# A change to a kernel

A Trainium2 kernel in Tile. Each change is traced through the code before it is run; then its result is given, and at the end why.

## The inputs

From the reference program:

~~~python
kernel_name = 'mk_cond_seq_d2_seqx_r2_ed7e4c'
~~~

The reference program's inputs, by name, type and shape:

~~~text
x: float32 [128, 128, 1024]
itok_B_1_2: int32 [128]
L0_cond_W_down: float32 [3, 1024, 512]
L0_cond_b_down: float32 [3, 512]
L0_cond_W_up: float32 [3, 512, 1024]
L0_cond_b_up: float32 [3, 1024]
L0_cond_gamma: float32 [3, 1024]
L0_cond_beta: float32 [3, 1024]
L1_cond_W_down: float32 [3, 1024, 512]
L1_cond_b_down: float32 [3, 512]
L1_cond_W_up: float32 [3, 512, 1024]
L1_cond_b_up: float32 [3, 1024]
L1_cond_ln_w: float32 [3, 1024]
L1_cond_ln_b: float32 [3, 1024]
~~~

## The kernel

This version passes the check below. Lines that stand in the diff are not repeated here, as marked.

~~~python
import heapq
import itertools
from contextlib import ExitStack
import concourse.bass as bass
import concourse.tile as tile
from concourse import mybir
from concourse.bass import ds, ts
from concourse._compat import with_exitstack
F32 = mybir.dt.float32
I32 = mybir.dt.int32
AF = mybir.ActivationFunctionType
ALU = mybir.AluOpType
ENG = mybir.EngineType
AX = mybir.AxisListType
IN_ORDER = mybir.DependencyInfo(mybir.DependencyClass.NoSync, mybir.DependencyReason.DATA)
P = 128
SQ = 32
NQ = P // SQ
LN_EPS = 1e-05
@with_exitstack
def kernel_body(
    ctx: ExitStack,
    tc: tile.TileContext,
    x: bass.AP,
    itok: bass.AP,
    layers: list,
    out: bass.AP,
):
    nc = tc.nc
    B, S, H = x.shape
    R, _, K = layers[0][0].shape
# ... lines 32 to 38 stand in the diff
    work = ctx.enter_context(tc.tile_pool(name="work", bufs=2))
    small = ctx.enter_context(tc.tile_pool(name="small", bufs=3))
    psum = ctx.enter_context(tc.tile_pool(name="psum", bufs=2, space=bass.MemoryType.PSUM))
    dram = ctx.enter_context(tc.tile_pool(name="mid", bufs=1, space=bass.MemoryType.DRAM))
    NI = NPAIR + 1
    hd = [dram.tile([2, S, K], F32, tag=f"hd{n}", name=f"hd{n}") for n in range(NI)]
    mid = [dram.tile([2, S, H], F32, tag=f"mid{n}", name=f"mid{n}") for n in range(NI)]
# ... lines 46 to 74 stand in the diff
        return t
    def bias_table(v, tag):
        n = v.shape[1] // 2
        t = table(v, tag)
# ... lines 79 to 218 stand in the diff
            engines=engines,
            min_val=0,
# ... lines 221 to 231 stand in the diff
        for s, src in enumerate(srcs):
            n = src.shape[-1] // NQ
            for q in range(NQ):
                nc.sync.dma_start(
                    t[s][ts(q, SQ)], src[:, ts(q, n)].rearrange("(a t) c -> t a c", t=SQ)
                )
    def x_of(layer, n, engine):
        if layer:
            return [mid[n][s] for s in range(2)]
        return [x[ds(i, 1)].rearrange("o s h -> (o s) h") for i in samples(n, engine)]
    def winograd_sums(dst, a):
        half = a.shape[2] // 2
        a11, a12, a21, a22 = (a[:, i, ts(k, half)] for i in range(2) for k in range(2))
        nc.gpsimd.tensor_tensor(dst[:, 1], a11, a21, ALU.subtract)
        nc.gpsimd.tensor_tensor(a21, a21, a22, ALU.add)
        nc.gpsimd.tensor_tensor(dst[:, 0], a21, a11, ALU.subtract)
        nc.gpsimd.tensor_tensor(dst[:, 2], a12, dst[:, 0], ALU.subtract)
    def product(ps, a, w, r, cols, start=False):
        n = a.shape[1]
        for j in range(n):
# ... lines 252 to 258 stand in the diff
            )
    BANKS = {"b": 3, "a": 2, "e": 3}
    def bank(t, tag):
        return psum.tile([P, 512], F32, tag=t, name=f"{t}{tag}", bufs=BANKS[t])
    def seeded(t, tag, bias, r, cols):
        ps = bank(t, tag)
        k = "be".index(t)
# ... lines 266 to 324 stand in the diff
            self.xq = [
                flat("q", 4, f"xq{self.tag}_{s}", H).rearrange("p (a c) -> p a c", a=NQ)
                for s in range(2)
            ]
            quartered(self.xq, x_of(self.layer, self.n, ENG.SP))
        def load_rest(self):
            pass
        def prepare(self):
            self.a = flat("t", 3, "xT" + self.tag).rearrange("p (s j c) -> p s j c", s=2, c=P)
            for s in range(2):
                nc.vector.transpose(
                    self.a[:, s].rearrange("p j (a t) -> p j a t", t=SQ),
                    self.xq[s].rearrange("p a (j i) -> p j a i", i=SQ),
                )
            self.sums = None
            if self.n < NPAIR:
                self.sums = flat("s", 3, "S" + self.tag, 1792)[:, 0:1536].rearrange(
# ... lines 342 to 350 stand in the diff
            return self.h[:, s, ts(k, K // 2)]
        def begin(self, s, k, ps):
            nc.scalar.copy(self.part(s, k), ps[:, 0 : K // 2])
        def end(self, s, k, ps):
            y = self.part(s, k)
            nc.vector.tensor_tensor(y, ps[:, 0 : K // 2], y, ALU.add)
            nc.scalar.activation(y, y, AF.Gelu)
        def whole(self, s, k, ps):
            nc.scalar.activation(self.part(s, k), ps[:, 0 : K // 2], AF.Gelu)
        def finish(self):
            at = 12.5
            return [(at, lambda: nc.scalar.dma_start(hd[self.n].rearrange("s p n -> p s n"), self.h))]
# ... lines 363 to 369 stand in the diff
            self.hq = flat("q", 4, "hq" + self.tag, H).rearrange(
                "p (s a c) -> p s a c", s=2, a=NQ
            )
            quartered([self.hq[:, s] for s in range(2)], [hd[self.n][s] for s in range(2)])
        def load_rest(self):
            self.x = flat("t", 3, "x" + self.tag).rearrange("p (s n) -> p s n", s=2)
            for s, src in enumerate(x_of(self.layer, self.n, ENG.SP)):
                nc.sync.dma_start(self.x[:, s], src)
        def prepare(self):
            both = flat("s", 3, "hT" + self.tag, 1792)
            self.a = both[:, 0:1024].rearrange("p (s j c) -> p s j c", s=2, c=P)
            for s in range(2):
                nc.vector.transpose(
                    self.a[:, s].rearrange("p j (a t) -> p j a t", t=SQ),
                    self.hq[:, s].rearrange("p a (j i) -> p j a i", i=SQ),
                )
            self.sums = None
# ... lines 387 to 393 stand in the diff
        def part(self, s, k):
            return self.x[:, s, ts(k, H // 2)]
        def begin(self, s, k, ps):
            y = self.part(s, k)
            nc.vector.tensor_tensor(y, ps, y, ALU.add)
        def end(self, s, k, ps):
            y = self.part(s, k)
            nc.vector.scalar_tensor_tensor(
                y, ps, 1.0, y, ALU.mult, ALU.add, accum_out=self.stat[:, s, k : k + 1]
            )
        whole = end
# ... lines 405 to 411 stand in the diff
                    "p o n -> p (o n)"
                )
                def squares(s=s, box=box, one=one):
                    part, box["m"], box["v"] = one("part"), one("mean"), one("var")
                    nc.scalar.mul(part, self.stat[:, s], -1.0 / H)
                    m, v = box["m"][:, 0:1], box["v"][:, 0:1]
                    nc.scalar.activation(m, part[:, 0:1], AF.Identity, bias=part[:, 1:2])
                    box["o"] = flat("q", 4, f"o{self.tag}_{s}", H)
                    nc.scalar.activation(box["o"], self.x[:, s], AF.Square, bias=m, accum_out=v)
                    nc.scalar.activation(v, v, AF.Identity, bias=eps, scale=1.0 / H)
                    nc.gpsimd.tensor_tensor(v, v, mhalf[:, 0:1], ALU.pow)
                def scaled(s=s, box=box, row=row):
                    nc.vector.scalar_tensor_tensor(
                        box["o"], self.x[:, s], box["m"][:, 0:1], row(self.ph.gamma), ALU.add, ALU.mult
                    )
                def stored(s=s, box=box, row=row):
                    o, v = box["o"], box["v"][:, 0:1]
                    if s == 0:
                        nc.scalar.mul(o, o, v)
                        nc.gpsimd.tensor_tensor(o, o, row(self.ph.beta), ALU.add)
                    else:
                        nc.vector.scalar_tensor_tensor(o, o, v, row(self.ph.beta), ALU.mult, ALU.add)
                    if self.layer == 0:
                        dst = mid[self.n][s]
                    else:
                        i = reg(perm, 2 * self.n + s, [ENG.SP], B - 1)
                        dst = out[ds(i, 1)].rearrange("o s h -> (o s) h")
                    nc.sync.dma_start(dst, o)
                steps += [(t, squares), (t + 1.3, scaled), (t + 3.1, stored)]
            return steps
    SLOTS = 7
    events = []
# ... lines 444 to 479 stand in the diff
                item = box["item"]
                item.prepare()
                for time, step in item.products() + item.finish():
                    at(base + time, step)
            at(base + (-7.2 if ph is phases[2] and m < 3 else kind.PREPARE), go)
        if k + 1 < len(phases):
            nxt = phases[k + 1]
            if nxt.up:
                at(base - 2 * SLOTS, lambda nxt=nxt: nxt.load_bias("bu"))
                at(base - 2 * SLOTS + 3, nxt.set_bias)
                at(base - 2 * SLOTS, nxt.load_gamma)
                at(base + 2 * SLOTS - 1, nxt.load_beta)
            else:
                at(base + 1.6, lambda nxt=nxt: nxt.load_bias("bu"))
# ... lines 494 to 517 stand in the diff
            issued[i.engine] = i
_INS = [
    "x", "itok_B_1_2",
    "L0_cond_W_down", "L0_cond_b_down", "L0_cond_W_up", "L0_cond_b_up", "L0_cond_gamma", "L0_cond_beta",
    "L1_cond_W_down", "L1_cond_b_down", "L1_cond_W_up", "L1_cond_b_up", "L1_cond_ln_w", "L1_cond_ln_b",
]
def kernel(**inputs):
    import numpy as _np
    import concourse.bacc as _bacc
    import concourse.tile as _tile
    from concourse import mybir as _mybir
    from concourse.bass_utils import run_bass_kernel_spmd as _run
    nc = _bacc.Bacc("TRN2", target_bir_lowering=False, num_devices=1)
    arrays, args = {}, []
    for name in _INS:
        a = _np.ascontiguousarray(inputs[name])
        arrays[f"in_{name}_dram"] = a
        args.append(nc.dram_tensor(f"in_{name}_dram", a.shape, _mybir.dt.from_np(a.dtype), kind="ExternalInput").ap())
    shape = inputs["x"].shape
    out = nc.dram_tensor("out_0_dram", shape, F32, kind="ExternalOutput").ap()
    with _tile.TileContext(nc) as tc:
        kernel_body(tc, args[0], args[1], [args[2:8], args[8:14]], out)
    r = _run(nc, [arrays], core_ids=[0])
    return r.results[0]["out_0_dram"]
~~~

## The check

Each version is built for the chip and then run in the instruction-level simulator with its race detector on. The run must end, and the outputs must be finite and agree with the reference within bounds. A version can fail by a data race, a semaphore race, a deadlock, NaN or inf, wrong values, a read of memory that it has not written, or a refusal by the build. The simulator fills memory that was never written with NaN and refuses most reads of bytes that still belong to an earlier tile. Tile gives a tile its slot at its first write; tiles of one tag take their slots in the order in which the code first writes them, while other ready work may be reordered; a deadlock over slots is found when the kernel is built. The race detector takes semaphore waits and drains, with what follows from them, as order. Queue order serves between TensorE's matmuls and transposes, except in the row-tile case below; on another engine it does not order a compute instruction's write after an earlier compute instruction's read, whatever the distance. It also counts as data races, when nothing orders them, two engines on one PSUM bank and 32-partition quadrant, reads included; two matmuls from different row tiles of one tiling mode into one bank and quadrant; and two Pool instructions in which different Q7 cores both read or both write the same 16 partitions, the cores being counted from each operand's start partition. A wait on an engine's compute instruction covers its earlier compute instructions. Most reads of SBUF or PSUM bytes last written under another tensor's name are refused, padding included.

## Change 1, to the kernel above

~~~diff
--- before.py
+++ after.py
@@ -32,7 +32,6 @@
     assert S == P and B == P and H == 2 * K and R == 3
     NPAIR = (B - R + 1) // 2
     W = H
-    FIRST = ["B11", "B21", "T3", "B22", "T1", "T2", "T4"]
     ORDER = ["B11", "B21", "T2", "T1", "T3", "B22", "T4"]
     const = ctx.enter_context(tc.tile_pool(name="const", bufs=1))
     wpool = ctx.enter_context(tc.tile_pool(name="weights", bufs=1))
@@ -46,29 +45,26 @@
     scratch = {
         (layer, up): {
             t: dram.tile([P, R, W], F32, tag=f"{t}_{layer}{up}", name=f"{t}_{layer}{up}")
-            for t in ("T1", "T2", "T3", "T4")
+            for t in ORDER
         }
         for layer in range(2)
         for up in (0, 1)
     }
     def flat(tag, bufs, name, size=2048):
         return work.tile([P, size], F32, tag=tag, name=name, bufs=bufs)
-    def block_rows(layer, up, name, q, r):
-        w = layers[layer][2 if up else 0]
-        rows, cols = w.shape[1] // NQ, w.shape[2] // 2
-        k, n = int(name[1]) - 1, int(name[2]) - 1
-        src = w[r, ds(q * rows + k * rows // 2, rows // 2), ts(n, cols)]
-        return src.rearrange("(j i) c -> i j c", i=SQ)
-    def load_block(dst, layer, up, name, roles):
-        cols = layers[layer][2 if up else 0].shape[2] // 2
-        for q in range(NQ):
-            for k, r in enumerate(roles):
-                nc.sync.dma_start(
-                    dst[ts(q, SQ), k].rearrange("p (j c) -> p j c", c=cols),
-                    block_rows(layer, up, name, q, r),
-                )
-    def weight_tile(name):
-        return wpool.tile([P, R, W], F32, tag="w", name=name, bufs=8)
+    NSLOT = 8
+    wall = wpool.tile([P, NSLOT, R * W], F32, name="wall")
+    class Block:
+        def __init__(self, slot):
+            self.slot = slot
+            self.v = wall[:, slot].rearrange("p (r n) -> p r n", n=W)
+        def rhs(self, r, j, cols):
+            return self.v[:, ds(r, 1), ts(j, cols)]
+    class Half:
+        def __init__(self, v, half):
+            self.v, self.half = v, half
+        def rhs(self, r, j, cols):
+            return self.v[:, ds(r, 1), j, self.half]
     def table(v, tag):
         t = wpool.tile([P, R, H], F32, tag=tag, name=tag)[:, :, 0 : v.shape[1]]
         nc.scalar.dma_start(t, v.rearrange("(o r) n -> o r n", o=1).to_broadcast((P, R, v.shape[1])))
@@ -79,140 +75,175 @@
         def subtract():
             nc.vector.tensor_tensor(t[:, :, n:], t[:, :, n:], t[:, :, 0:n], ALU.subtract)
         return t, subtract
-    def first_weights():
-        t = {}
-        for name in ("B11", "B21", "B12", "B22"):
-            t[name] = weight_tile(name + "_00")
-            load_block(t[name], 0, 0, name, range(R))
-        return t
-    def first_sums(t):
-        for name in ("T1", "T2", "T4"):
-            t[name] = weight_tile(name + "_00")
+    rows_of = [
+        wall[:, 2 * k : 2 * k + 2]
+        .rearrange("p k n -> p (k n)")
+        .rearrange("p (r j h c) -> p r j h c", r=R, h=2, c=K // 2)
+        for k in range(2)
+    ]
+    def load_rows(k):
+        w = layers[0][0]
         for r in range(R):
-            nc.vector.tensor_tensor(t["T1"][:, r], t["B12"][:, r], t["B11"][:, r], ALU.subtract)
-            nc.vector.tensor_tensor(t["T2"][:, r], t["B22"][:, r], t["T1"][:, r], ALU.subtract)
+            for q in range(NQ):
+                src = w[r, ds(q * H // NQ + k * P, P), :].rearrange("(j i) c -> i j c", i=SQ)
+                nc.scalar.dma_start(
+                    rows_of[k][ts(q, SQ), r].rearrange("p j h c -> p j (h c)"), src
+                )
+    first_weights = {
+        "B11": Half(rows_of[0], 0),
+        "B21": Half(rows_of[1], 0),
+        "B22": Half(rows_of[1], 1),
+        "T3": Half(rows_of[0], 1),
+        "T1": Block(4),
+        "T2": Block(5),
+        "T4": Block(6),
+    }
+    def first_sum(name):
+        b11, b12, b21, b22 = (rows_of[k][:, :, :, h] for k in range(2) for h in range(2))
+        t1, t2, t4 = (
+            first_weights[n].v.rearrange("p r (j c) -> p r j c", c=K // 2) for n in ("T1", "T2", "T4")
+        )
+        o, a, b = {
+            "T1": (t1, b12, b11),
+            "T2": (t2, b22, t1),
+            "T3": (b12, b22, b12),
+            "T4": (t4, b21, t2),
+        }[name]
         for r in range(R):
-            nc.vector.tensor_tensor(t["B12"][:, r], t["B22"][:, r], t["B12"][:, r], ALU.subtract)
-            nc.vector.tensor_tensor(t["T4"][:, r], t["B21"][:, r], t["T2"][:, r], ALU.subtract)
-        t["T3"] = t.pop("B12")
-    def load_later(layer, up, r):
-        u = wpool.tile([P, 3, W], F32, tag="bu", name="sums_u")
-        v = wpool.tile([P, 3, W], F32, tag="gamma", name="sums_v")
-        for k, name in enumerate(("B11", "B12", "B22")):
-            load_block(u[:, k : k + 1], layer, up, name, [r])
-        load_block(v[:, 0:1], layer, up, "B21", [r])
-        return u, v
-    def later_sums(layer, up, r, u, v):
-        nc.vector.tensor_tensor(v[:, 1], u[:, 1], u[:, 0], ALU.subtract)
-        nc.vector.tensor_tensor(v[:, 2], u[:, 2], v[:, 1], ALU.subtract)
-        nc.vector.tensor_tensor(u[:, 1], u[:, 2], u[:, 1], ALU.subtract)
-        nc.vector.tensor_tensor(v[:, 0], v[:, 0], v[:, 2], ALU.subtract)
-        for name, src in (("T1", v[:, 1]), ("T2", v[:, 2]), ("T3", u[:, 1]), ("T4", v[:, 0])):
-            nc.sync.dma_start(scratch[layer, up][name][:, r], src)
-    def load_weight(t, layer, up, name):
-        t[name] = weight_tile(f"{name}_{layer}{up}")
-        if name[0] == "B":
-            load_block(t[name], layer, up, name, range(R))
-        else:
-            nc.sync.dma_start(t[name], scratch[layer, up][name])
+            nc.vector.tensor_tensor(o[:, r], a[:, r], b[:, r], ALU.subtract)
+    class Sums:
+        def __init__(self, layer, up, k):
+            self.w = layers[layer][2 if up else 0]
+            self.cols = self.w.shape[2] // 2
+            self.to = {name: t[:, k] for name, t in scratch[layer, up].items()}
+            self.k = k
+        def rows(self, name, q):
+            rows = self.w.shape[1] // NQ
+            k, n = int(name[1]) - 1, int(name[2]) - 1
+            src = self.w[ds(self.r, 1), ds(q * rows + k * rows // 2, rows // 2), ts(n, self.cols)]
+            return src.rearrange("o (j i) c -> i (o j) c", i=SQ)
+        def form(self, t, q):
+            return t[ts(q, SQ)].rearrange("p (j c) -> p j c", c=self.cols)
+        def load(self):
+            self.r = reg(from_first, self.k, [ENG.SP], R - 1)
+            u = wpool.tile([P, R, H], F32, tag="bu", name="sums_u")
+            v = wpool.tile([P, R, H], F32, tag="gamma", name="sums_v")
+            self.B11, self.B12, self.B22 = (u[:, k] for k in range(3))
+            self.T1, self.T2, self.B21 = (v[:, k] for k in range(3))
+            for name in ("B11", "B12", "B22", "B21"):
+                for q in range(NQ):
+                    nc.sync.dma_start(self.form(getattr(self, name), q), self.rows(name, q))
+        def copy(self, name):
+            for q in range(NQ):
+                nc.sync.dma_start(self.form(self.to[name], q), self.rows(name, q))
+        def sum(self, name):
+            o, a, b = {
+                "T1": (self.T1, self.B12, self.B11),
+                "T2": (self.T2, self.B22, self.T1),
+                "T3": (self.B12, self.B22, self.B12),
+                "T4": (self.B21, self.B21, self.T2),
+            }[name]
+            nc.vector.tensor_tensor(o, a, b, ALU.subtract)
+        def store(self):
+            for name, t in (("T1", self.T1), ("T2", self.T2), ("T3", self.B12), ("T4", self.B21)):
+                nc.sync.dma_start(self.to[name], t)
+    class Phase:
+        def __init__(self, layer, up):
+            self.layer, self.up, self.weights = layer, up, {}
+            self.vectors = layers[layer][3:] if up else layers[layer][1:2]
+        def load_bias(self, tag):
+            self.next_bias, self.subtract = bias_table(self.vectors[0], tag)
+        def set_bias(self):
+            self.subtract()
+            self.bias = self.next_bias
+        def load_gamma(self):
+            self.gamma = table(self.vectors[1], "gamma")
+        def load_beta(self):
+            self.beta = table(self.vectors[2], "beta")
     area = flat("s", 3, "sorting", 1792)
     used = [0]
-    def f32(shape, name):
-        n = 1
-        for k in shape[1:]:
-            n *= k
+    def f32(n):
         piece = area[:, used[0] : used[0] + n]
         used[0] += n
         assert used[0] <= 1152
-        if len(shape) == 3:
-            piece = piece.rearrange("p (a b) -> p a b", b=shape[2])
         return piece
-    def clamped(raw, shape, name):
-        low = f32(shape, name)
-        nc.vector.tensor_scalar(low, raw, float(-R), float(R - 1), ALU.max, ALU.min)
-        wrap = f32(shape, name)
-        nc.vector.tensor_scalar(wrap, low, 0.0, float(R), ALU.is_lt, ALU.mult)
-        nc.vector.tensor_tensor(low, low, wrap, ALU.add)
-        return low
-    raw_row = const.tile([P, B], I32, name="raw_row")
-    nc.sync.dma_start(raw_row, itok.rearrange("(o b) -> o b", o=1).to_broadcast((P, B)))
-    raw_col = const.tile([P, 1], I32, name="raw_col")
-    nc.sync.dma_start(raw_col, itok.rearrange("(b o) -> b o", o=1))
-    weights = first_weights()
+    def counted(o, in0, scalar, op0, in1):
+        n = in0.shape[1]
+        nc.vector.scalar_tensor_tensor(
+            junk[:, 0:n], in0, scalar, in1, op0, ALU.mult, accum_out=o
+        )
+    raw = const.tile([P, B], I32, name="raw")
+    nc.sync.dma_start(raw, itok.rearrange("(o b) -> o b", o=1).to_broadcast((P, B)))
+    load_rows(0)
+    phases = [Phase(layer, up) for layer in range(2) for up in (0, 1)]
+    phases[0].load_bias("beta")
+    load_rows(1)
     iota_i = const.tile([P, B], I32, name="iota_i")
     nc.gpsimd.iota(iota_i, [[1, B]], base=0, channel_multiplier=0)
     iota_c = const.tile([P, 1], I32, name="iota_c")
     nc.gpsimd.iota(iota_c, [[0, 1]], base=0, channel_multiplier=1)
-    iota_row, iota_col = f32([P, B], "iota_row"), f32([P, 1], "iota_col")
-    nc.vector.tensor_copy(iota_row, iota_i)
-    nc.vector.tensor_copy(iota_col, iota_c)
-    mhalf = const.tile([P, 2], F32, name="mhalf")
-    nc.vector.memset(mhalf, -0.5)
-    eps = const.tile([P, 1], F32, name="eps")
-    nc.vector.memset(eps, LN_EPS)
-    role_row = clamped(raw_row, [P, B], "role_row")
-    role_col = clamped(raw_col, [P, 1], "role_col")
-    eq, lower = f32([P, B], "eq"), f32([P, B], "lower")
-    nc.vector.tensor_scalar(eq, role_row, role_col, None, ALU.is_equal)
-    nc.vector.tensor_scalar(lower, iota_row, iota_col, None, ALU.is_lt)
-    nc.vector.tensor_tensor(lower, lower, eq, ALU.mult)
-    rank = f32([P, 1], "rank")
-    nc.vector.tensor_reduce(rank, lower, AX.X, ALU.add)
-    count = f32([P, R], "count")
-    hit = f32([P, B], "hit")
-    for r in range(R):
-        nc.vector.tensor_scalar(hit, role_row, float(r), None, ALU.is_equal)
-        nc.vector.tensor_reduce(count[:, r : r + 1], hit, AX.X, ALU.add)
-    count_i = const.tile([P, R], I32, name="count_i")
-    nc.vector.tensor_copy(count_i, count)
-    odd_i = const.tile([P, R], I32, name="odd_i")
-    nc.vector.tensor_scalar(odd_i, count_i, 1, None, ALU.bitwise_and)
-    odd, even = f32([P, R], "odd"), f32([P, R], "even")
-    nc.vector.tensor_copy(odd, odd_i)
-    nc.vector.tensor_tensor(even, count, odd, ALU.subtract)
-    own = f32([P, 3], "own")
-    nc.vector.memset(own, 0.0)
-    pref = f32([P, R, 3], "pref")
-    nc.vector.memset(pref, 0.0)
-    sel = f32([P, R], "sel")
-    for r in range(R):
-        nc.vector.tensor_copy(pref[:, r, 0:1], even[:, r : r + 1])
-        if r:
-            nc.vector.tensor_tensor(
-                pref[:, r, 1:2], pref[:, r - 1, 1:2], even[:, r - 1 : r], ALU.add
-            )
-            nc.vector.tensor_tensor(
-                pref[:, r, 2:3], pref[:, r - 1, 2:3], odd[:, r - 1 : r], ALU.add
-            )
-        nc.vector.tensor_scalar(sel[:, r : r + 1], role_col, float(r), None, ALU.is_equal)
-        nc.vector.scalar_tensor_tensor(
-            own, pref[:, r], sel[:, r : r + 1], own, ALU.mult, ALU.add
-        )
-    slot, left, move = f32([P, 1], "slot"), f32([P, 1], "left"), f32([P, 1], "move")
-    nc.vector.tensor_tensor(slot, own[:, 1:2], rank, ALU.add)
-    nc.vector.tensor_tensor(left, rank, own[:, 0:1], ALU.is_ge)
-    nc.vector.scalar_tensor_tensor(
-        move, own[:, 2:3], float(B - R + 1), slot, ALU.add, ALU.subtract
-    )
-    nc.vector.scalar_tensor_tensor(slot, move, left, slot, ALU.mult, ALU.add)
-    onehot = f32([P, B], "onehot")
-    nc.vector.tensor_scalar(onehot, iota_row, slot, None, ALU.is_equal)
-    def gathered(col, name):
-        wide = f32([P, SQ], name + "_wide")
-        nc.vector.tensor_copy(wide, col.to_broadcast((P, SQ)))
-        ps = psum.tile([P, 512], F32, tag="a", name=name + "_ps", bufs=2)
-        nc.tensor.matmul(ps[0:SQ, 0:B], wide, onehot, start=True, stop=True)
-        t = const.tile([1, B], I32, name=name)
-        nc.vector.tensor_copy(t, ps[0:1, 0:B])
-        return t
     zero = area[:, 1152:1792]
     nc.gpsimd.memset(zero, 0.0)
     for t in ("b", "e"):
         for k in range(3):
             ps = psum.tile([P, 512], F32, tag=t, name=f"{t}_{k}", bufs=3)
             nc.tensor.matmul(ps, zero[:, 0:P], zero[:, P:640], start=True, stop=True)
-    perm = gathered(iota_col, "perm")
-    role = gathered(role_col, "role")
+    iota_row, iota_col, junk, ones = f32(B), f32(1), f32(B), f32(B)
+    lower, ident, wide = f32(B), f32(B), f32(SQ)
+    mhalf = const.tile([P, 2], F32, name="mhalf")
+    nc.vector.memset(mhalf, -0.5)
+    eps = const.tile([P, 1], F32, name="eps")
+    nc.vector.memset(eps, LN_EPS)
+    nc.vector.memset(ones, 1.0)
+    nc.vector.tensor_copy(iota_row, iota_i)
+    nc.vector.tensor_copy(iota_col, iota_c)
+    nc.vector.tensor_scalar(lower, iota_row, iota_col, None, ALU.is_lt)
+    nc.vector.tensor_scalar(ident, iota_row, iota_col, None, ALU.is_equal)
+    nc.vector.tensor_copy(wide, iota_col.to_broadcast((P, SQ)))
+    role_row, role_col = f32(B), f32(1)
+    nc.vector.tensor_scalar(role_row, raw, float(-R), float(R - 1), ALU.max, ALU.min)
+    nc.vector.tensor_scalar(junk, role_row, 0.0, float(R), ALU.is_lt, ALU.mult)
+    nc.vector.tensor_tensor(role_row, role_row, junk, ALU.add)
+    counted(role_col, role_row, 1.0, ALU.mult, ident)
+    rank, count, odd, even = f32(1), f32(R), f32(R), f32(R)
+    counted(rank, role_row, role_col, ALU.is_equal, lower)
+    for r in range(R):
+        counted(count[:, r : r + 1], role_row, float(r), ALU.is_equal, ones)
+    count_i = const.tile([P, R], I32, name="count_i")
+    nc.vector.tensor_copy(count_i, count)
+    nc.vector.tensor_scalar(count_i, count_i, 1, None, ALU.bitwise_and)
+    nc.vector.tensor_copy(odd, count_i)
+    nc.vector.tensor_tensor(even, count, odd, ALU.subtract)
+    base_, rest, own, slot, left, move = (f32(1) for _ in range(6))
+    counted(base_, iota_row[:, 0:R], role_col, ALU.is_lt, even)
+    counted(rest, iota_row[:, 0:R], role_col, ALU.is_lt, odd)
+    counted(own, iota_row[:, 0:R], role_col, ALU.is_equal, even)
+    nc.vector.tensor_tensor(slot, base_, rank, ALU.add)
+    nc.vector.tensor_tensor(left, rank, own, ALU.is_ge)
+    nc.vector.scalar_tensor_tensor(move, rest, float(B - R + 1), slot, ALU.add, ALU.subtract)
+    nc.vector.scalar_tensor_tensor(slot, move, left, slot, ALU.mult, ALU.add)
+    onehot = f32(B)
+    nc.vector.tensor_scalar(onehot, iota_row, slot, None, ALU.is_equal)
+    def gathered(name):
+        ps = psum.tile([P, 512], F32, tag="a", name=name + "_ps", bufs=2)
+        nc.tensor.matmul(ps[0:SQ, 0:B], wide, onehot, start=True, stop=True)
+        t = const.tile([1, B], I32, name=name)
+        nc.vector.tensor_copy(t, ps[0:1, 0:B])
+        return t, ps[0:1, 0:B]
+    perm, _ = gathered("perm")
+    nc.vector.tensor_copy(wide, role_col.to_broadcast((P, SQ)))
+    role, role_ps = gathered("role")
+    role_f, turn_f = ones[0:1], ident[0:1]
+    nc.vector.tensor_copy(role_f, role_ps)
+    nc.vector.tensor_scalar(turn_f, role_f, role_f[:, 0:1], None, ALU.subtract)
+    nc.vector.tensor_scalar(junk[0:1], turn_f, 0.0, float(R), ALU.is_lt, ALU.mult)
+    place = const.tile([1, B], I32, name="place")
+    nc.vector.tensor_tensor(place, turn_f, junk[0:1], ALU.add)
+    ahead = f32(R)[0:1]
+    nc.vector.tensor_scalar(ahead, iota_row[0:1, 0:R], role_f[:, 0:1], None, ALU.add)
+    nc.vector.tensor_scalar(junk[0:1, 0:R], ahead, float(R), float(-R), ALU.is_ge, ALU.mult)
+    from_first = const.tile([1, R], I32, name="from_first")
+    nc.vector.tensor_tensor(from_first, ahead, junk[0:1, 0:R], ALU.add)
     def reg(t, s, engines, top):
         return nc.values_load(
             t[0:1, s : s + 1],
@@ -221,11 +252,20 @@
             max_val=top,
             skip_runtime_bounds_check_because="computed on the chip, always in this range",
         )
-    def roles(n, engines):
+    def roles(n, engines, t):
         if n < NPAIR:
-            r = reg(role, 2 * n, engines, R - 1)
+            r = reg(t, 2 * n, engines, R - 1)
             return [r, r]
-        return [reg(role, 2 * n + s, engines, R - 1) for s in range(2)]
+        return [reg(t, 2 * n + s, engines, R - 1) for s in range(2)]
+    def set_roles(item, engines):
+        first = item.ph is phases[0]
+        item.rr = roles(item.n, engines + [ENG.PE] * first, role)
+        if first:
+            item.places = item.rr
+        elif item.first_of_phase:
+            item.places = [0, 0]
+        else:
+            item.places = roles(item.n, [ENG.PE], place)
     def samples(n, engine):
         return [reg(perm, 2 * n + s, [engine], B - 1) for s in range(2)]
     def quartered(t, srcs):
@@ -252,7 +292,7 @@
             nc.tensor.matmul(
                 ps[:, 0:cols],
                 a[:, j],
-                w[:, ds(r, 1), ts(j, cols)],
+                w.rhs(r, j, cols),
                 start=start and j == 0,
                 stop=j == n - 1,
                 skip_group_check=True,
@@ -266,59 +306,62 @@
         nc.scalar.copy(ps[:, 0:cols], bias[:, ds(r, 1), ts(k, cols)].rearrange("p o n -> p (o n)"))
         return ps
     def item_products(item, cols):
-        n, a, w, rr, sums = item.n, item.a, item.w, item.rr, item.sums
+        n, a, w, rr, sums = item.n, item.a, item.ph.weights, item.rr, item.sums
         half = a.shape[2] // 2
         A = lambda i, k: a[:, i, ts(k, half)]
         ps = {}
         seed = lambda t, key, r: ps.update({key: seeded(t, item.tag, item.ph.bias, r, cols)})
         if n < NPAIR:
-            r = rr[0]
+            r, place_ = rr[0], item.places[0]
             def s1():
-                product(ps["b"], A(0, 0), w["B11"], r, cols)
+                product(ps["b"], A(0, 0), w["B11"], place_, cols)
                 item.begin(0, 0, ps["b"])
             def s2():
                 ps["a"] = bank("a", item.tag)
-                product(ps["a"], A(0, 1), w["B21"], r, cols, True)
+                product(ps["a"], A(0, 1), w["B21"], place_, cols, True)
                 item.end(0, 0, ps["a"])
             def s3():
-                product(ps["b"], sums[:, 0], w["T2"], r, cols)
+                product(ps["b"], sums[:, 0], w["T2"], place_, cols)
                 item.begin(0, 1, ps["b"])
             def s4():
-                product(ps["e"], A(1, 0), w["T1"], r, cols)
+                product(ps["e"], A(1, 0), w["T1"], place_, cols)
                 item.begin(1, 1, ps["e"])
             def s5():
-                product(ps["b"], sums[:, 1], w["T3"], r, cols)
+                product(ps["b"], sums[:, 1], w["T3"], place_, cols)
                 item.end(1, 1, ps["b"])
             def s6():
-                product(ps["e"], sums[:, 2], w["B22"], r, cols)
+                product(ps["e"], sums[:, 2], w["B22"], place_, cols)
                 item.end(0, 1, ps["e"])
             def s7():
-                product(ps["b"], A(1, 1), w["T4"], r, cols)
+                product(ps["b"], A(1, 1), w["T4"], place_, cols)
                 item.whole(1, 0, ps["b"])
-            steps = [(2 * i, f) for i, f in enumerate((s1, s2, s3, s4, s5, s6, s7))]
-            return steps + [(item.SEED, lambda: seed("b", "b", r)), (1.5, lambda: seed("e", "e", r))]
-        def left_over(s):
-            r = rr[s]
-            def t1():
-                product(ps[s, "b"], A(s, 0), w["B11"], r, cols)
+            t1, t2 = (-4.9, -4.8) if item.early else (0, 2)
+            steps = [(t1, s1), (t2, s2)]
+            steps += [(2 * i, f) for i, f in enumerate((s3, s4, s5, s6, s7), 2)]
+            tb = -5.5 if item.early else item.SEED
+            return steps + [(tb, lambda: seed("b", "b", r)), (1.5, lambda: seed("e", "e", r))]
+        steps = []
+        for s in range(2):
+            r, place_ = rr[s], item.places[s]
+            def t1(s=s, place_=place_):
+                product(ps[s, "b"], A(s, 0), w["B11"], place_, cols)
                 item.begin(s, 1, ps[s, "b"])
-                product(ps[s, "b"], A(s, 1), w["B21"], r, cols)
+            def t2(s=s, place_=place_):
+                product(ps[s, "e"], A(s, 0), w["T1"], place_, cols)
+            def t3(s=s, place_=place_):
+                product(ps[s, "b"], A(s, 1), w["B21"], place_, cols)
                 item.whole(s, 0, ps[s, "b"])
-            def t2():
-                product(ps[s, "e"], A(s, 0), w["T1"], r, cols)
-                product(ps[s, "e"], A(s, 1), w["B22"], r, cols)
+            def t4(s=s, place_=place_):
+                product(ps[s, "e"], A(s, 1), w["B22"], place_, cols)
                 item.end(s, 1, ps[s, "e"])
-            return [
-                (6 * s + item.SEED, lambda: seed("b", (s, "b"), r)),
-                (6 * s - 1, lambda: seed("e", (s, "e"), r)),
-                (6 * s, t1),
-                (6 * s + 3, t2),
-            ]
-        return left_over(0) + left_over(1)
+            steps += [(1.75 * s + 3.5 * i, f) for i, f in enumerate((t1, t2, t3, t4))]
+            steps.append((2.5 * s - 4, lambda s=s, r=r: seed("b", (s, "b"), r)))
+            steps.append((1.5 * s + 0.5, lambda s=s, r=r: seed("e", (s, "e"), r)))
+        return steps
     class Down:
         LOAD, REST, PREPARE, SEED = -11.9, -11.8, -8.8, -4
         def __init__(self, ph, n):
-            self.ph, self.layer, self.n, self.w = ph, ph.layer, n, ph.weights
+            self.ph, self.layer, self.n = ph, ph.layer, n
             layer = ph.layer
             self.tag = f"d{layer}_{n}"
         def load(self):
@@ -342,9 +385,9 @@
                     "p (m j c) -> p m j c", m=3, c=P
                 )
                 winograd_sums(self.sums, self.a)
-            self.rr = roles(self.n, [ENG.PE, ENG.Activation])
+            set_roles(self, [ENG.Activation])
         def products(self):
-            return [(0 if self.n < NPAIR else -0.5, self.first)] + item_products(self, K // 2)
+            return [(-5 if self.early else -0.5, self.first)] + item_products(self, K // 2)
         def first(self):
             self.h = flat("h", 2, "h" + self.tag, K * 2).rearrange("p (s n) -> p s n", s=2)
         def part(self, s, k):
@@ -363,7 +406,7 @@
     class Up:
         LOAD, REST, PREPARE, SEED = -11.5, -7, -5.5, -4
         def __init__(self, ph, n):
-            self.ph, self.layer, self.n, self.w = ph, ph.layer, n, ph.weights
+            self.ph, self.layer, self.n = ph, ph.layer, n
             layer = ph.layer
             self.tag = f"u{layer}_{n}"
         def load(self):
@@ -387,7 +430,7 @@
             if self.n < NPAIR:
                 self.sums = both[:, 1024:1792].rearrange("p (m j c) -> p m j c", m=3, c=P)
                 winograd_sums(self.sums, self.a)
-            self.rr = roles(self.n, [ENG.PE, ENG.DVE, ENG.Pool, ENG.Activation])
+            set_roles(self, [ENG.DVE, ENG.Pool, ENG.Activation])
             self.stat = small.tile([P, 2, 2], F32, tag="stat", name="stat" + self.tag)
         def products(self):
             return item_products(self, H // 2)
@@ -405,7 +448,7 @@
         def finish(self):
             steps = []
             for s in range(2):
-                t = (10.4 if self.n < NPAIR else 6 * s + 3.4) if s == 0 else 12.4
+                t = (10.4, 12.4)[s] if self.n < NPAIR else (10.9, 12.65)[s]
                 one = lambda n: small.tile([P, 2], F32, tag=n, name=n + self.tag, bufs=6)
                 box = {}
                 row = lambda t, s=s: t[:, ds(self.rr[s], 1), :].rearrange(
@@ -444,36 +487,25 @@
     count_ = itertools.count()
     def at(time, step):
         heapq.heappush(events, (time, next(count_), step))
-    class Phase:
-        def __init__(self, layer, up):
-            self.layer, self.up, self.weights = layer, up, {}
-            self.vectors = layers[layer][3:] if up else layers[layer][1:2]
-        def load_bias(self, tag):
-            self.next_bias, self.subtract = bias_table(self.vectors[0], tag)
-        def set_bias(self):
-            self.subtract()
-            self.bias = self.next_bias
-        def load_gamma(self):
-            self.gamma = table(self.vectors[1], "gamma")
-        def load_beta(self):
-            self.beta = table(self.vectors[2], "beta")
-    phases = [Phase(layer, up) for layer in range(2) for up in (0, 1)]
-    phases[0].load_bias("beta")
+    phases[0].weights = first_weights
     phases[0].set_bias()
-    phases[0].weights = weights
-    first_sums(weights)
-    later = [(ph.layer, ph.up, r) for ph in phases[1:] for r in range(R)]
-    sequence = list(range(NPAIR // 2)) + [NPAIR] + list(range(NPAIR // 2, NPAIR))
+    later = [Sums(ph.layer, ph.up, k) for ph in phases[1:] for k in range(R)]
+    left_over_at = NPAIR // 2
+    sequence = list(range(left_over_at)) + [NPAIR] + list(range(left_over_at, NPAIR))
     for k, ph in enumerate(phases):
         for m, n in enumerate(sequence):
             base = SLOTS * (k * NI + m)
             box = {}
             kind = Up if ph.up else Down
             def load(box=box, ph=ph, n=n, kind=kind, m=m):
-                box["item"] = kind(ph, n)
+                item = box["item"] = kind(ph, n)
+                item.first_of_phase = m == 0
+                item.early = ph is phases[0] and m == 1
                 if ph is phases[2] and m == 0:
-                    box["item"].SEED = -0.6
-                box["item"].load()
+                    item.SEED = -0.6
+                if m == left_over_at + 1:
+                    item.SEED = -1.5
+                item.load()
             at(base + kind.LOAD, load)
             at(base + kind.REST, lambda box=box: box["item"].load_rest())
             def go(box=box, base=base):
@@ -494,24 +526,39 @@
                 at(base + 4.2, nxt.set_bias)
                 at(base + SLOTS * NI // 2, lambda nxt=nxt: nxt.load_bias("beta"))
                 at(base + SLOTS * NI // 2 + 3, nxt.set_bias)
-            names = FIRST if k == 0 else ORDER
-            for i, name in enumerate(ORDER):
-                free = 2 * ORDER.index(names[i - 1]) if i else -SLOTS
-                at(
-                    base + free + 0.75,
-                    lambda nxt=nxt, name=name: load_weight(nxt.weights, nxt.layer, nxt.up, name),
-                )
+            if k == 0:
+                places = [(7, -SLOTS), (5, 4), (4, 6), (0, 8), (1, 8), (2, 10), (3, 10)]
+                spare = 6
+            else:
+                slots = [spare] + [ph.weights[name].slot for name in ORDER]
+                places = [(slot, 2 * i - 2) for i, slot in enumerate(slots[:-1])]
+                places[0], spare = (slots[0], -SLOTS), slots[-1]
+            for name, (slot, free) in zip(ORDER, places):
+                nxt.weights[name] = block = Block(slot)
+                def load_part(k, to=block, src=scratch[nxt.layer, nxt.up][name]):
+                    nc.sync.dma_start(to.v[:, k], src[:, k])
+                at(base + free + 0.75, lambda f=load_part: f(0))
+                later_on = 0.8 if free < 0 else SLOTS + 0.75
+                for k_ in range(1, R):
+                    at(base + free + later_on, lambda f=load_part, k_=k_: f(k_))
     for i, job in enumerate(later):
-        uv = []
-        at(SLOTS * (4 + 2 * i) + 0.25, lambda job=job, uv=uv: uv.extend(load_later(*job)))
-        at(SLOTS * (5 + 2 * i) + 0.25, lambda job=job, uv=uv: later_sums(*job, *uv))
+        start = SLOTS * (3 + 3 * i)
+        at(start + 0.25, job.load)
+        for t, name in zip((2.25, 4.25, 6.25), ("B11", "B21", "B22")):
+            at(start + t, lambda job=job, name=name: job.copy(name))
+        for t, name in zip((7.3, 8.8, 10.6, 12.3), ("T1", "T2", "T3", "T4")):
+            at(start + t, lambda job=job, name=name: job.sum(name))
+        at(start + 16.25, job.store)
+    for t, name in zip((-9, 2.3, 4.1, 6.1), ("T1", "T2", "T3", "T4")):
+        at(t, lambda name=name: first_sum(name))
     issued = {}
     traced = nc.cur_bb.bb.instructions
+    done = 0
     while events:
-        step = heapq.heappop(events)[2]
-        before = len(traced)
-        step()
-        for i in traced[before:]:
+        heapq.heappop(events)[2]()
+        new = traced[done:]
+        done = len(traced)
+        for i in new:
             last = issued.get(i.engine)
             if last is not None:
                 tc.add_manual_dep(i, last.name, IN_ORDER, reason="order of the steps")
~~~

### Trace

1. Hunks in order, with H = W = 1024, K = 512, NPAIR = 63, NI = 64.
- `FIRST` is dropped.
- `scratch` gains B11, B21, B22; tag `w` becomes one tile `wall` [128, 8, 3072].
- `rows_of`, `load_rows`, `first_sum`, `Sums` (tags `bu`, `gamma`); sorting rewritten with `counted`; new tables `place`, `from_first`; zeroing matmuls move up.
- `set_roles` picks `places`.
- `product` calls `w.rhs`.
- Step times: early item, left-over item, seeds on banks `b`, `e`.
- `Down.first` moves to -0.5 or -5 (tag `h`).
- `Up` uses `set_roles`; left-over finish moves to 10.9, 12.65.
- Slot tables, `SEED` overrides, `Sums` schedule, `done = 0`.

2. Space. `wall` holds 8 × 12288 bytes, as the eight `w` slots did. `area` takes 128+1+128+128+128+128+32 = 673, +129 = 802, +10 = 812, +6 = 818, +128 = 946, +3 = 949, under the asserted 1152, where `zero` begins.

3. Do the first weights land as `Half` reads them? `rows_of[k]` has 6144 elements = 3 × j × 2 × 256, so j = 4. The source rows are q·256 + k·128, 128 of them, the old `q * rows + k * rows // 2`. All 512 columns fill `(h c)`, so (k, h) = (0,0), (0,1), (1,0), (1,1) are B11, B12, B21, B22, the order unpacked in `first_sum`. T1 is formed at -9, T2 at 2.3, T3 over `b12` at 4.1, T4 at 6.1. Item 0 reads T2 at 4, T1 at 6, T3 at 8, T4 at 12, each after its write. T1 is the only other reader of `b12` and precedes the overwrite.

4. Sorting. `role_col` sums `role_row * ident`, the diagonal. `rank` sums equal roles times `lower`. `base_` sums `even[i]` for i < role, `rest` does so over `odd`, and `own` picks `even[role]`; these are the old `pref` columns. Does `accum_out` add when op1 is `mult`? The Trainium skill does not say for VectorE; the printed lines treat it as a row sum, and this stays an open point. `junk` is written before each read, `ones` and `ident` are reused as `role_f` and `turn_f` after their last counting use, and both SBUF inputs of every instruction start at partition 0. The two readers of `role_ps` are both on VectorE, so no second reading engine meets that bank. `wide` is rewritten after the `perm` matmul read it, a dependency on one tile that Tile tracks.

5. Rotation. With role[0] = 2, `from_first` = 2, 0, 1 (sums 2, 3, 4, minus 3 from 3 up). `place` for roles 0, 1, 2 is 1, 2, 0, and part 1 holds role 0, part 2 role 1, as needed. `sequence[0]` is item 0, whose place is role[0] − role[0] = 0, matching `[0, 0]`. Biases, gamma and beta still use the unrotated `rr`, and phase 0 uses unrotated weights with `places = rr`.

6. `Sums`. Down: 128 rows, j = 4, 256 columns; up: 64 rows, j = 2, 512 columns; both fill 1024. The four subtractions equal the old ones, with B12 overwritten after T1 and B21 after T2 exists. Job i loads at 21(i+1) + 0.25 and stores at +16.25, before the next load takes `bu` and `gamma` at +21.25. The last stores at 205.25, well ahead of `load_bias("bu")` at 441 − 14. `copy` writes B11, B21, B22 and `store` writes T1 to T4 for parts 0 to 2, so all seven scratch tensors are full before any `load_part`.

7. Slots, phase 0 to 1, times relative to the last item (a pair, n = 62), which reads B11 at 0, B21 2, T2 4, T1 6, T3 8, B22 10, T4 12. Is a slot overwritten early? Slot 7 was unused. Slot 5 (T2) loads at 4.75, slot 4 (T1) at 6.75, slots 0 and 1 (B11, T3) at 8.75, slots 2 and 3 (B21, B22) at 10.75; slot 6 (T4) is left spare. Each load follows its last reader. The next item reads part 0 at 7, 9, 11, 13, 15, 17, 19 against loads at -6.25, 4.75, 6.75, 8.75, 8.75, 10.75, 10.75. Parts 1 and 2 load at -6.2, 11.75, 13.75, 15.75, 15.75, 17.75, 17.75; the second item reads at 14, 16, 18, 20, 22, 24, 26.

8. Phase 1 to 2: `slots` = [6, 7, 5, 4, 0, 1, 2, 3]. B21 takes 7 (old B11, read at 0) at 0.75, T2 takes 5 (old B21, read at 2) at 2.75, through T4 into 2 (old B22, read at 10) at 10.75; spare is 3. For phase 3, `slots` = [3, 6, 7, 5, 4, 0, 1, 2] repeats the pattern. Part 0 of T4 lands before 19 and its other parts at 17.75, before 26.

9. Banks `b` (3 slots). Early: item 0 holds -4 to 12, item 1 from 1.5, item 2 from 10; item 3 seeds at 17, after item 0 has freed. Left-over at 0: the two pairs before it end at -2 and 5. Its seed at -4 takes the third slot, that at -1.5 the one freed at -2. The next pair, `SEED = -1.5`, seeds at 5.5, after 5; the one after at 10, with a slot free since 7.

10. Banks `e` (3 slots): the previous pair holds -5.5 to 3, the left-over seeds come at 0.5 and 2, the next at 8.5, then 15.5 after 10.5. Never more than three are live. The seeds rely on set bits: the Trainium skill, "PSUM — Partial Sum Buffer", states that ScalarE writes leave the bits alone and that a matmul without the first flag adds where they are set. The six zeroing matmuls still cover 512 columns of each `b` and `e` slot, and `start=True` otherwise appears only on tag `a`.

11. Tag `h` (2 slots): item 0 from -0.5 to 12.5, item 1 from 2 to 19.5, item 2 from 13.5, item 3 from 20.5, each one unit after a release. Left-over: `end(s, 1)` comes at 10.5 and 12.25, after `begin` at 0 and 1.75 and `whole` at 7 and 8.75, and before the finishes at 12.5, or 10.9 and 12.65. Tag `q` around an up left-over: 9.5–15.5, 10.9–14, 12.65–15.75, next at 16.5, three live of four. Every step time lies after its `go` (-5.5 against -8.8; -4 against -5.5).

12. `done = 0` chains the preamble per engine too. The edges run in trace order, the direction of every data dependency, and the slot waits above point to earlier steps, so no cycle forms from these alone. What the block held before `kernel_body` is not printed.

13. No fault follows from the printed lines. The riskiest new access is `load_part` writing `wall` while the old phase still multiplies from it; the table `places = [(7, -SLOTS), (5, 4), (4, 6), (0, 8), ...]` with `+ 0.75` closes it. The open points are the sum under `accum_out` (wrong values), the build's handling of register-offset DRAM-to-DRAM copies and of the preamble edges (refusal). The version should pass.

Verdict before the run: it passes the check (chance of passing: 74 in 100).

### Result

The version passed the check. It also gave the right result on a Trainium2 chip.

## Why change 1 passed

A near version deadlocked:

~~~text
DeadlockException: Deadlock detected!
Tile bd0_63_2985 (needed by I-2986, InstTensorCopy from kernel.py::306) is waiting for a slot of tag 'b' of pool 'psum' (bufs=3); all of that tag's slots are held by bd0_29_2827, bd0_30_2906, bd0_63_2978.
Tile xqd0_34_0_3180 (needed by I-3188, InstDMACopy from kernel.py::275) is waiting for a slot of tag 'q' of pool 'work' (bufs=4); all of that tag's slots are held by xqd0_32_0_3031, xqd0_32_1_3032, xqd0_33_0_3106, xqd0_33_1_3107.
If the tiles on a line above must be live at the same time, raise bufs= for their tag or give some of them another tag.
  line 585, in kernel: with _tile.TileContext(nc) as tc:
~~~

From that version to this one:

~~~diff
--- before.py
+++ after.py
@@ -356,5 +356,5 @@
                 item.end(s, 1, ps[s, "e"])
             steps += [(1.75 * s + 3.5 * i, f) for i, f in enumerate((t1, t2, t3, t4))]
-            steps.append((1.75 * s - 4, lambda s=s, r=r: seed("b", (s, "b"), r)))
+            steps.append((2.5 * s - 4, lambda s=s, r=r: seed("b", (s, "b"), r)))
             steps.append((1.5 * s + 0.5, lambda s=s, r=r: seed("e", (s, "e"), r)))
         return steps
~~~

The place that the near version exposes is PSUM tag `b` (3 slots) at the left-over item `n = NPAIR` = 63, which needs two `b` banks. Times are relative to its base. Pairs 29 and 30 hold a slot each until `s7`, at -14 + 12 = -2 and -7 + 12 = 5. The first seed, at -4, takes the third slot. The second needs pair 29's.

Two rules decide the case. Tile assigns a slot at the first write, here the `nc.scalar.copy` in `seeded`. The code then chains each engine's instructions in step order with `tc.add_manual_dep(i, last.name, IN_ORDER, ...)`. In `Down`, pair 29's last reader is `whole`, an `nc.scalar.activation`, on the same engine, so the seed must be traced after it. `2.5 * s - 4` gives -1.5, after -2.

The near version's `1.75 * s - 4` gives -2.25. The copy waits for a slot, and the activation that would free one is chained behind the copy. The message shows this: `bd0_63_2985` waits while `bd0_29_2827`, `bd0_30_2906` and `bd0_63_2978` hold the three slots. The line on tag `q` is likely a consequence, the transposes that free `xqd0_32_0_3031` and the others being stalled behind that cycle. Tile found it while building, so no program reached a chip.

The trace in hindsight. Step 9 decided it: the seed at -1.5 takes the slot freed at -2; it did not name the ScalarE chain that makes the order binding. Step 11 is false on tag `h`: "item 0 from -0.5", "from 2", "from 13.5", "from 20.5", "one unit after a release" count from `first`, the `tile()` call. The first writes, in `begin`, come at 0, 2.1, 14 and 21, the last two 1.5 after a release; the conclusion stands. Step 13 ranked `load_part` riskiest; the near run failed at the `b` seed. The result settles the sum under `accum_out`, the register-offset DRAM copies and the preamble edges, where step 12 lacked printed lines.

To carry over. When step times move in a kernel that chains each engine's instructions in trace order, count the live tiles of each tag at every first write. Where the tag is full, check that the last reader of the slot to be freed does not wait behind that write, by data or by the chained order: where both run on one chained engine, it must be traced before that write.
